# A change to a kernel

A Trainium2 kernel in raw Bass. Each change is traced through the code before it is run; then its result is given, and at the end why.

## The inputs

The reference program's inputs, by name, type and shape:

~~~text
x: float32 [8, 512, 256]
cond_1024: float32 [8, 256]
mask_BxS_bk1: bool [8, 512]
L0_cond_Wq: float32 [256, 256]
L0_cond_bq: float32 [256]
L0_cond_Wk: float32 [256, 256]
L0_cond_bk: float32 [256]
L0_cond_Wv: float32 [256, 256]
L0_cond_bv: float32 [256]
L0_cond_Wo: float32 [256, 256]
L0_cond_bo: float32 [256]
L0_cond_Wln1: float32 [256, 512]
L0_cond_bln1: float32 [512]
L0_cond_Wln2: float32 [256, 512]
L0_cond_bln2: float32 [512]
L0_cond_W1: float32 [256, 1024]
L0_cond_b1: float32 [1024]
L0_cond_W2: float32 [1024, 256]
L0_cond_b2: float32 [256]
L1_cond_W_mod: float32 [256, 1536]
L1_cond_b_mod: float32 [1536]
L1_cond_W_qkv: float32 [256, 3072]
L1_cond_W_out: float32 [1024, 256]
L1_cond_b_out: float32 [256]
L1_cond_W1: float32 [256, 1024]
L1_cond_b1: float32 [1024]
L1_cond_W2: float32 [1024, 256]
L1_cond_b2: float32 [256]
L2_cond_qkv_w: float32 [768, 256]
L2_cond_qkv_b: float32 [768]
L2_cond_proj_w: float32 [256, 256]
L2_cond_proj_b: float32 [256]
L2_cond_fc1_w: float32 [1024, 256]
L2_cond_fc1_b: float32 [1024]
L2_cond_fc2_w: float32 [256, 1024]
L2_cond_fc2_b: float32 [256]
L2_cond_ada_w: float32 [1536, 256]
L2_cond_ada_b: float32 [1536]
L3_cond_norm1_w: float32 [256]
L3_cond_norm1_b: float32 [256]
L3_cond_norm2_w: float32 [256]
L3_cond_norm2_b: float32 [256]
L3_cond_adaln1_W: float32 [256, 768]
L3_cond_adaln1_b: float32 [768]
L3_cond_adaln2_W: float32 [256, 768]
L3_cond_adaln2_b: float32 [768]
L3_cond_in_proj_W: float32 [256, 1024]
L3_cond_conv_w: float32 [512, 1, 4]
L3_cond_conv_b: float32 [512]
L3_cond_x_proj_W: float32 [512, 80]
L3_cond_dt_proj_W: float32 [16, 512]
L3_cond_dt_proj_b: float32 [512]
L3_cond_A_log: float32 [512, 32]
L3_cond_Dp: float32 [512]
L3_cond_out_proj_W: float32 [512, 256]
L3_cond_w1: float32 [256, 384]
L3_cond_w2: float32 [256, 384]
L3_cond_w3: float32 [384, 256]
~~~

## The kernel

This version passes the check below. Parts that the changes do not touch are left out, as marked.

~~~python
import concourse.bass as bass
from concourse import mybir
import math
from contextlib import ExitStack
from dataclasses import dataclass
FP32 = mybir.dt.float32
FP32R = mybir.dt.float32r
BF16 = mybir.dt.bfloat16
U8 = mybir.dt.uint8
ALU = mybir.AluOpType
ACT = mybir.ActivationFunctionType
AX = mybir.AxisListType
P = 128
B, T, D = 8, 512, 256
KEPT = 2
# ... lines 16 to 18 left out
GH = 4
# ... lines 20 to 25 left out
HD = 16
# ... lines 27 to 29 left out
DI = 2 * D
IC = DI // P
NS = 32
DTR = D // 16
NJ = 2
HB = P // NJ
DTL = NS
# ... lines 37 to 41 left out
class Semaphores:
# ... lines 43 to 47 left out
        self.each, self.batch = dict(each), 0
        self.lacking = dict(lacking)
    def __getitem__(self, name):
        return self.of[name]
# ... lines 52 to 58 stand in the diff
        self.region = {name: n for n, (_, _, names) in enumerate(regions) for name in names.split()}
        self.next = [start for start, _, _ in regions]
        self.end = [end for _, end, _ in regions]
    def __call__(self, name, shape, dt):
# ... lines 63 to 66 left out
        assert self.next[n] <= self.end[n], (self.tag, name, self.next[n], self.end[n])
# ... lines 68 to 71 left out
class First:
    S: object
    load: object
# ... lines 75 to 77 left out
    scaled: object
# ... lines 79 to 81 left out
    scale: int
# ... lines 83 to 110 left out
    def modulate(self, nc, act, c, of):
# ... lines 112 to 114 left out
        nc.scalar.activation(self.hT[:, c, :], of, ACT.Identity, bias=self.cur[:, self.shift + c:self.shift + c + 1],
                             scale=self.cur[:, self.scale + c:self.scale + c + 1]).then_inc(self.S["hT"], 1)
# ... lines 117 to 123 left out
class Norm:
    def __init__(self, sb, S, ident, half, eps):
        self.S, self.ident, self.half, self.eps = S, ident, half, eps
# ... lines 127 to 135 left out
        S = self.S
# ... lines 137 to 141 left out
    def scaled(self, nc, dve, x, n):
        S = self.S
        dve.wait_ge(*S.at("rstd", n + 1))
        if n or S.batch:
            dve.wait_ge(*S.at("hT_filled", DC * n))
        for t in range(TT):
            nc.vector.tensor_scalar(self.xn[:, t, :], x[:, t, :], self.mv[:, n, t, 0:1], self.rs[:, n, t:t + 1],
                                    ALU.subtract, ALU.mult).then_inc(S["xn"], 1)
    def gpsimd(self, nc, pool, n):
        S = self.S
# ... lines 152 to 157 left out
        S = self.S
# ... lines 159 to 164 left out
    def scalar(self, nc, act, n, banks, hT, cur, scale, shift):
        S = self.S
        for c in range(DC):
            act.wait_ge(*S.at("hT_filled", DC * n + c + 1))
            nc.scalar.activation(hT[:, c, :], banks[c], ACT.Identity, bias=cur[:, shift + c:shift + c + 1],
                                 scale=cur[:, scale + c:scale + c + 1]).then_inc(S["hT"], 1)
class NormAhead:
    def __init__(self, norm, consts, sb, hT, mod0, n_mod, scale, shift):
        self.norm, self.x, self.mod, self.hT = norm, consts["x"], consts["mod"], hT
        self.mod0, self.n_mod, self.scale, self.shift = mod0, n_mod, scale, shift
# ... lines 175 to 180 left out
    def scaled(self, nc, dve, b, n):
        self.norm.scaled(nc, dve, self.of(b), n)
# ... lines 183 to 191 left out
    def first(self, nc, banks):
# ... lines 193 to 208 left out
        self.S, self.mod, self.columns = S, mod, columns
        self.rows = sb("gate_rows", [P, len(columns), D], FP32)
        self.dram = nc.dram_tensor(f"{tag}_gates_dram", (B, len(columns), D), FP32, kind="Internal").ap()
# ... lines 212 to 223 left out
def residual(nc, dve, S, banks, bias, gate, tmp, x_b, n, filled):
    steps = (bias is not None) + (gate is not None) + 1
# ... lines 226 to 237 left out
    dve.wait_ge(*S.at("res", 2 * steps * (n + 1)))
AHEAD_AT = 5
def mlp_tensor(nc, pe, S, banks, hT, w1, w2, g, norm, ahead=None):
# ... lines 241 to 255 left out
    for t in range(TT):
# ... lines 257 to 259 left out
        if t % 2:
            last.then_inc(S["down_filled"], 1)
# ... lines 262 to 267 left out
class Modulation:
    FIRST, REST = range(0, MOD1), range(MOD1, MODS)
    def __init__(self, nc, consts, io, sb, banks):
# ... lines 271 to 280 left out
        sem = nc.alloc_semaphore
# ... lines 282 to 372 left out
def narrow_attention_layer(nc, consts, io, tag, mod0, eps, masked, spill, pool_of, regions):
# ... lines 374 to 398 left out
    if True:
        sb = Arena(nc, tag, regions)
# ... lines 401 to 424 left out
        scratch = nc.dram_tensor(f"{tag}_parts_dram", (DC, 2, P, SPLIT, T), BF16, kind="Internal").ap()
# ... lines 426 to 431 left out
        S = Semaphores(pool_of, LN_SEMS + [
            "load", "ones", "ones_in", "late", "cur", "gate_out", "gate_rows", "qk_filled", "v_filled", "qk", "part1", "rest", "part2",
            "part3", "v", "parts_out0", "parts_out1", "parts_out2", "parts_out3", "stacks0", "stacks1", "valid_in",
            "mask_in", "max_filled", "max_taken", "max_high", "max_low", "max_turned", "max_rows", "st_filled",
            "exp", "av", "oT", "turned", "rec", "normed", "oT_norm", "y_filled", "res", "up_filled", "gelu",
            "down_filled", "mlp_out", "mlp_res"], {
# ... lines 438 to 451 left out
        LOADS, LATE = 6, 5 + 2 * GH
        def load(sp):
            for to, of in ((wq, "wq"), (wk, "wk"), (wv, "wv")):
                sp.dma_start(to[:, :, :], io[tag + of].rearrange("(c p) n -> p c n", p=P)).then_inc(S["load"], 16)
            sp.dma_start(bqk[:, 0:DC], io[tag + "bq"]).then_inc(S["load"], 16)
            sp.dma_start(bqk[:, DC:2 * DC], io[tag + "bk"]).then_inc(S["load"], 16)
            sp.dma_start(bv[:, :], io[tag + "bv"].unsqueeze(0).broadcast_to([P, D])).then_inc(S["load"], 16)
        def late_sync(sp):
            for to, of in ((w1, "w1"), (w2, "w2")):
                sp.dma_start(to[:, :, :], io[tag + of].rearrange("(c p) n -> p c n", p=P)).then_inc(S["late"], 16)
            for to, of in ((bo, "bo"), (b2, "b2")):
                sp.dma_start(to[:, :], io[tag + of].unsqueeze(0).broadcast_to([P, D])).then_inc(S["late"], 16)
            sp.dma_start(b1[:, :], io[tag + "b1"]).then_inc(S["late"], 16)
# ... lines 465 to 467 left out
            for j in range(GH):
                for k in range(2):
                    row = (2 * j + k) * HD
                    sp.dma_start(wo[row:row + HD, :, :], wo_v[j, k]).then_inc(S["late"], 16)
        def valid_sync(sp, b):
            if masked:
                sp.dma_start(pm[:, :], io["valid"][bass.ds(b, 1), :].broadcast_to([P, T])).then_inc(S["valid_in"], 16)
# ... lines 475 to 602 left out
        def first_tensor_project(pe):
            pe.wait_ge(*S.at("load", 16 * LOADS))
# ... lines 605 to 621 left out
        def first_vector_stats(dve):
            dve.wait_ge(*S.at("load", 16 * LOADS))
# ... lines 624 to 658 left out
        first = First(
# ... lines 660 to 861 left out
        def scalar_batch(act, b, F):
# ... lines 863 to 866 left out
            for n in range(0, TILES, 2):
# ... lines 868 to 870 left out
                nc.scalar.activation(probs[:, n % SLOTS:n % SLOTS + 2, :], pair(n), ACT.Exp,
                                     scale=float(HD) ** -0.5).then_inc(S["exp"], 1)
# ... lines 873 to 905 left out
            if more:
                for k in range(2):
                    act.wait_ge(*S.at("down_filled", k + 1))
# ... lines 909 to 912 left out
        def tensor_batch(pe, b, F):
# ... lines 914 to 959 left out
            if b == 0:
                pe.wait_ge(*S.at("late", 16 * LATE))
# ... lines 962 to 1008 left out
            for t in range(TT):
                for j in range(MC):
# ... lines 1011 to 1013 left out
                    if t % 2 and j == MC - 1:
                        last.then_inc(S["down_filled"], 1)
# ... lines 1016 to 1056 left out
def wide_attention_layer(nc, consts, io, tag, mod0, eps, pool_of, regions):
# ... lines 1058 to 1060 left out
    PAIRS = H // 2
    UNITS = PAIRS * TT
# ... lines 1063 to 1066 left out
    LEAD_PAIRS = 2
# ... lines 1068 to 1073 left out
    if True:
        sb = Arena(nc, tag, regions)
# ... lines 1076 to 1092 left out
        S = Semaphores(pool_of, LN_SEMS + [
            "load", "late", "cur", "gate_out", "gate_rows", "proj_filled", "proj", "st_filled", "neg_max", "exp", "rec",
            "normed", "tr_filled0", "tr_filled1", "probs_T0", "probs_T1", "av", "oT", "y_filled", "res", "up_filled",
            "gelu", "down_filled"], {
            "cur_ahead": 1, "stats": 2 * TT, "aggr": 2 * TT, "var_eps": 2, "rstd": 2, "xn": 2 * TT, "hT_filled": 2 * DC,
            "hT": 2 * DC, "cur": 1, "gate_rows": 16, "proj_filled": PROJ, "proj": PROJ,
# ... lines 1099 to 1106 left out
        QK, TR, PV, PROJ_BANK = 0, 4, 6, 7
        UP_BANKS = (2, 3, 4, 5)
        def load(sp):
            for to, of in ((wq, "wq"), (wk, "wk"), (wv, "wv")):
                sp.dma_start(to[:, :, :], io[tag + of].rearrange("(c p) n -> p c n", p=P)).then_inc(S["load"], 16)
        def late_sync(sp):
            for to, of in ((wo, "wo"), (w1, "w1"), (w2, "w2")):
                sp.dma_start(to[:, :, :], io[tag + of].rearrange("(c p) n -> p c n", p=P)).then_inc(S["late"], 16)
            for to, of in ((bo, "bo"), (b2, "b2")):
                sp.dma_start(to[:, :], io[tag + of].unsqueeze(0).broadcast_to([P, D])).then_inc(S["late"], 16)
            sp.dma_start(b1[:, :], io[tag + "b1"]).then_inc(S["late"], 16)
        def project(pair, which, to):
# ... lines 1119 to 1123 left out
            else:
                both = slice(pair // 2 * 2 * P, (pair // 2 + 1) * 2 * P)
# ... lines 1126 to 1147 left out
        def take_max(u):
            both = psum[:, QK + 2 * (u % 2):QK + 2 * (u % 2) + 2, :]
# ... lines 1150 to 1163 left out
        def first_tensor_project(pe):
            pe.wait_ge(*S.at("load", 16 * 3))
# ... lines 1166 to 1193 left out
        first = First(
# ... lines 1195 to 1199 left out
        pair_of = lambda m: (m // 3 + LEAD_PAIRS) % PAIRS
# ... lines 1201 to 1284 left out
        def scalar_batch(act, b, F):
# ... lines 1286 to 1295 left out
            for u in range(UNITS):
# ... lines 1297 to 1309 left out
                if u in AHEAD_AT_UNIT and more:
# ... lines 1311 to 1313 left out
                    nc.scalar.activation(hT[:, c, :], bank[PROJ_BANK], ACT.Identity,
                                         bias=ahead.cur[:, shift1 + c:shift1 + c + 1],
                                         scale=ahead.cur[:, scale1 + c:scale1 + c + 1]).then_inc(S["hT"], 1)
# ... lines 1317 to 1342 left out
        def tensor_batch(pe, b, F):
# ... lines 1344 to 1405 left out
            for u in range(0, UNITS, 2):
                both = (u, u + 1)
# ... lines 1408 to 1424 left out
            if b == 0:
                pe.wait_ge(*S.at("late", 16 * 6))
# ... lines 1427 to 1448 left out
            if more:
                pe.wait_ge(*S.at("proj", PROJ - 2))
                project(pair_of(PROJ - 1), (PROJ - 1) % 3, proj_bank(PROJ - 1))
# ... lines 1452 to 1476 left out
            for t in range(TT):
                for j in range(MC):
# ... lines 1479 to 1481 left out
                    if t % 2 and j == MC - 1:
                        last.then_inc(S["down_filled"], 1)
# ... lines 1484 to 1518 left out
        return first, body
def mamba_layer(nc, consts, io, tag, mod0, eps, spilled, store, store_half, pool_of, regions):
    ident, ones, mod, x = consts["ident"], consts["ones"], consts["mod"], consts["x"]
    shift1, scale1, gate1, shift2, scale2, gate2 = (k * DC for k in range(6))
    n_mod = 6 * DC
    PAD = TAPS - 1
# ... lines 1525 to 1535 stand in the diff
    pool_scaled = lambda groups: sum(pool_ops(k) for k in range(2, min(groups + 1, 2 * GROUPS))) \
        + (pool_ops(0) + pool_ops(1) if groups == UNITS // IC else 0)
# ... lines 1538 to 1544 stand in the diff
    ROWS = DTL + 2 * NS
    dt_rows = (slice(0, DTL), slice(2 * NS, 2 * NS + DTL))
    c_rows = (slice(DTL, DTL + NS), slice(0, NS))
    b_rows = (slice(DTL + NS, DTL + 2 * NS), slice(NS, 2 * NS))
# ... lines 1549 to 1556 stand in the diff
        xpw = sb("xproj", [P, IC, DTL + ROWS], FP32)
        dtw = sb("dtw", [ROWS, DI], FP32)
        wout = sb("wout", [P, IC, D], FP32)
        w1, w2 = sb("w1", [P, DC, HID], FP32), sb("w2", [P, DC, HID], FP32)
# ... lines 1561 to 1563 left out
        a_neg = sb("a_neg", [P, GROUPS, IC, 2], FP32)
# ... lines 1565 to 1568 left out
        dtx_T = sb("dtx_T", [P, 2, TT, DI], FP32)
        b_T = sb("b_T", [P, 2, TT, NS], FP32)
        dt_rep = sb("dt_rep", [P, 2, IC, 2, T], FP32)
        mid_st, mid_mv = sb("mid_stats", [P, TT, 6], FP32), sb("mid_mean_var", [P, TT, 2], FP32)
        mid_ve, mid_rs, mid_bias = (sb(n, [P, TT], FP32) for n in ("mid_var_eps", "mid_rstd", "mid_bias"))
        S = Semaphores(pool_of, LN_SEMS + [
            "zeroed", "load", "load_a", "a_neg", "gather", "late", "cur", "gate_out", "gate_rows", "pads", "in_filled", "in_taken", "tap0", "taps", "xs",
            "dc_filled", "dc", "bT_filled", "bT", "c_out", "dt_filled", "dt", "y_first", "y_init", "dtx",
            "dtxT_filled", "dtxT_fwd", "dtxT_back", "zero", "c_rep", "dtxB", "dtxB_pool", "dtxB_vec", "decay", "bx_filled", "scan",
            "hc", "hc_last", "norm_bias", "mlp_add", "y_sum", "y_added", "gated", "y_filled", "res", "up_filled", "tanh", "silu", "prod",
            "down_filled"], {
            "cur_ahead": 1, "stats": 2 * TT, "aggr": 2 * TT, "var_eps": 2, "rstd": 2, "xn": 2 * TT, "hT_filled": 2 * DC,
# ... lines 1581 to 1588 stand in the diff
        s_spill, s_out, x_dram = spilled
        s_dt_rep = [nc.alloc_semaphore(f"{tag}_dt_rep{c}") for c in range(IC)]
        PER_CHUNK = 16 * 2 * NJ
        dt_rep_of = lambda b: PER_CHUNK * (b + 1)
        s_dt_back = nc.alloc_semaphore(f"{tag}_dt_back")
# ... lines 1594 to 1604 left out
        c_dram = nc.dram_tensor(f"{tag}_c_dram", (2, NS, T), FP32, kind="Internal").ap()
# ... lines 1606 to 1608 left out
        dc = sb("dt_and_c", [ROWS, 2, T], FP32)
        gates = Gates(nc, tag, sb, S, mod, [mod0 + gate1, mod0 + gate2])
        tmp = sb("res_tmp", [P, 2, 2, D], FP32)
        x_slot = lambda b: x[:, b % KEPT, :, :]
        hT_mlp = x[:, KEPT + 3, :, :].rearrange("p (c u) d -> p c (u d)", c=DC)
        mlp_tmp = x[:, KEPT + 3, :, :].rearrange("p (k u) d -> p k u d", k=2)
        hid = x[:, KEPT + 4:KEPT + 6, :, :].rearrange("p b t d -> p (b t d)")[:, 0:HC * T].rearrange("p (j t) -> p j t", t=T)
        xp = sb("x_padded", [P, IC, T + 2 * PAD], FP32)
# ... lines 1617 to 1623 stand in the diff
        hc_rest = sb("hc", [P, HCS - 3, 2, T], FP32)
        def hc_of(i):
            n = i % HCS
            if n >= 3:
                return hc_rest[:, n - 3, :, :]
            return x[:, KEPT + n, :, :].rearrange("p (s u) d -> p s (u d)", s=2)
        def zero_gpsimd(pool):
            nc.gpsimd.memset(xpw[:, :, :], 0.0).then_inc(S["zeroed"], 1)
            nc.gpsimd.memset(dtw[:, :], 0.0).then_inc(S["zeroed"], 1)
        def load(sp):
            sp.dma_start(win[:, :, :], io[tag + "win"].rearrange("(c p) n -> p c n", p=P)).then_inc(S["load"], 16)
            sp.dma_start(cw[:, :, :], io[tag + "conv_w"].rearrange("(c p) k -> p c k", p=P)).then_inc(S["load"], 16)
            sp.dma_start(cb[:, :], io[tag + "conv_b"]).then_inc(S["load"], 16)
            xpv = io[tag + "xp"].rearrange("(c p) n -> p c n", p=P)
            sp.wait_ge(*S.at("zeroed", 2))
            sp.dma_start(xpw[:, :, c_rows[0]], xpv[:, :, DTR + NS:DTR + 2 * NS]).then_inc(S["load"], 16)
            sp.dma_start(xpw[:, :, b_rows[0]], xpv[:, :, DTR:DTR + NS]).then_inc(S["load"], 16)
            for w, col in ((0, 0), (1, ROWS)):
                sp.dma_start(xpw[:, :, col:col + DTR], xpv[:, :, 0:DTR]).then_inc(S["load"], 16)
                sp.dma_start(dtw[dt_rows[w].start:dt_rows[w].start + DTR, :], io[tag + "dtw"]).then_inc(S["load"], 16)
        LOADS = 9
        def late_sync(sp):
            for to, of in ((wout, "wout"), (w1, "w1"), (w2, "w2"), (w3, "w3")):
                sp.dma_start(to[:, :, :], io[tag + of].rearrange("(c p) n -> p c n", p=P)).then_inc(S["late"], 16)
# ... lines 1648 to 1650 left out
        def negative_a(act):
            act.wait_ge(*S.at("load_a", 48))
            nc.scalar.activation(a_neg[:, :, :, :], a_neg[:, :, :, :], ACT.Exp).then_inc(S["a_neg"], 1)
            act.wait_ge(*S.at("a_neg", 1))
            nc.scalar.activation(a_neg[:, :, :, :], a_neg[:, :, :, :], ACT.Copy, scale=-1.0).then_inc(S["a_neg"], 1)
# ... lines 1656 to 1663 stand in the diff
                nc.scalar.activation(dtx_B[:, (k + 1) % 2, t, :, j, :],
                                     dtx_T[:, w, t, :].rearrange("p (b d) -> p b d", d=HB), ACT.Copy,
                                     scale=b_T[:, w, t, NJ * g + j:NJ * g + j + 1]).then_inc(S["dtxB"], 1)
        def scale_last(k, ops):
            w, g, _ = split(k * IC)
            for op in ops:
                t, j = op // NJ, op % NJ
                nc.gpsimd.tensor_scalar(dtx_B[:, (k + 1) % 2, t, :, j, :],
                                        dtx_T[:, w, t, :].rearrange("p (b d) -> p b d", d=HB),
                                        b_T[:, w, t, NJ * g + j:NJ * g + j + 1], 1.0,
                                        ALU.mult, ALU.mult).then_inc(S["dtxB_pool"], 1)
        def scale_first(dve):
            w, g, _ = split(0)
            for op in range(VEC_OPS):
                t, j = op // NJ, op % NJ
                nc.vector.tensor_scalar(dtx_B[:, 1, t, :, j, :], dtx_T[:, w, t, :].rearrange("p (b d) -> p b d", d=HB),
                                        b_T[:, w, t, NJ * g + j:NJ * g + j + 1], None,
                                        ALU.mult).then_inc(S["dtxB_vec"], 1)
# ... lines 1682 to 1689 stand in the diff
            k, c = i // IC, i % IC
            for s in range(2):
                for t in range(TT):
# ... lines 1693 to 1695 left out
            last.then_inc(S["bx_filled"], 1)
        def between_sync(sp):
# ... lines 1698 to 1700 left out
            for c in range(IC):
                sp.wait_ge(*S.at("dt", c + 1))
                for s in range(2):
                    for j in range(NJ):
                        sp.dma_start(dt_rep[half(j), 0, c, s, :], dt_all[half(s), c, 0, :]).then_inc(s_dt_rep[c], 16)
            sp.wait_ge(*S.at("c_out", 32))
        def back_sync(sp):
            for c in range(IC):
                for s in range(2):
                    for j in range(NJ):
                        sp.dma_start(dt_rep[half(j), 1, c, s, :], dt_all[half(s), c, 1, :]).then_inc(s_dt_back, 16)
# ... lines 1712 to 1726 left out
        def tail_vector(dve, x_end):
# ... lines 1728 to 1752 left out
            residual(nc, dve, S, bank[0:2], None, gates.rows[:, 1, :], mlp_tmp, x_end, 1, "down_filled")
        def tail_scalar(act):
# ... lines 1755 to 1757 left out
            def take_rows(k):
                for c in range(DC):
                    act.wait_ge(*S.at("hT_filled", DC * k + c + 1))
                    nc.scalar.activation(hT_mlp[:, c, cols(k)], bank[c][:, cols(k)], ACT.Identity,
                                         bias=cur[:, shift2 + c:shift2 + c + 1],
                                         scale=cur[:, scale2 + c:scale2 + c + 1]).then_inc(S["hT"], 1)
# ... lines 1764 to 1774 left out
        def tail_tensor(pe):
# ... lines 1776 to 1801 left out
            for k in range(2):
# ... lines 1803 to 1808 left out
                last.then_inc(S["down_filled"], 1)
        def between_gpsimd(pool, end, begin):
# ... lines 1811 to 1813 left out
            if begin and end:
                pool.wait_ge(*S.at("scan", UNITS))
                pads(pool)
            if end:
# ... lines 1818 to 1828 stand in the diff
            dve.wait_ge(*S.at("pads", 2))
            for c in chunks:
                for j in range(1, TAPS):
# ... lines 1832 to 1839 left out
        def between_vector(dve, x_end, nxt, gate):
            end, begin = x_end is not None, nxt < B
            if begin and end:
# ... lines 1843 to 1848 left out
            elif end:
# ... lines 1850 to 1858 left out
            def take_back(c):
                dve.wait_ge(*S.at("dtxT_filled", 2 * c + 2))
                nc.vector.tensor_copy(dtx_T[:, 1, :, c * P:(c + 1) * P],
                                      dtxT_bank(c, 1).rearrange("p (t d) -> p t d", t=TT)).then_inc(S["dtxT_back"], 1)
# ... lines 1863 to 1867 left out
            if end:
# ... lines 1869 to 1874 left out
            if end:
                norm.scaled(nc, dve, x_end, 1)
            y_init(2)
            y_init(3)
            if end:
# ... lines 1880 to 1895 left out
            dve.wait_ge(*S.at("dtxT_fwd", IC))
# ... lines 1897 to 1904 left out
        def take_x(act, banks, scanned=False):
            act.wait_ge(*S.at("pads", 2))
            for c in range(IC):
# ... lines 1908 to 1913 left out
                for w in range(2):
                    src = xp[:, c, 0:T] if w == 0 else xp[:, c, T + 2 * PAD - 1:2 * PAD - 1:-1]
                    nc.scalar.activation(xs[:, c, w, :], src, ACT.Identity, bias=cb[:, c:c + 1],
                                         scale=cw[:, c, 0:1]).then_inc(S["tap0"], 1)
        def between_scalar(act, end, begin, nxt):
            if begin and end:
# ... lines 1920 to 1922 left out
            elif end:
# ... lines 1924 to 1928 left out
            def y_first(c):
                act.wait_ge(*S.at("xs", 2 * (c + 1)))
                if end:
                    act.wait_ge(*S.at("gated", c + 1))
                nc.scalar.activation(y[:, c, :], xs[:, c, 0, :], ACT.Copy,
                                     scale=dp[:, c:c + 1]).then_inc(S["y_first"], 1)
# ... lines 1935 to 1942 left out
            def take_forward(c):
                act.wait_ge(*S.at("dtxT_filled", 2 * c + 1))
                nc.scalar.activation(dtx_T[:, 0, :, c * P:(c + 1) * P],
                                     dtxT_bank(c, 0).rearrange("p (t d) -> p t d", t=TT),
                                     ACT.Copy).then_inc(S["dtxT_fwd"], 1)
# ... lines 1948 to 1959 left out
            for w in range(2):
                act.wait_ge(*S.at("dc_filled", w + 1))
                nc.scalar.activation(dc[:, w, :], bank[DC_BANKS[w]][0:ROWS, :], ACT.Copy).then_inc(S["dc"], 1)
# ... lines 1963 to 1966 left out
            if not end:
                negative_a(act)
            first_decay(act, 0, nxt)
            take_forward(2)
            take_forward(3)
# ... lines 1972 to 1977 stand in the diff
                first_decay(act, i, nxt)
            if end:
                tanh_up(act, 0, 0)
        def tanh_up(act, j, behind):
            act.wait_ge(*S.at("up_filled", j + 1 - behind))
            nc.scalar.activation(hid[:, j, :], bank[UP_BANKS[j][0]], ACT.Tanh, scale=0.5).then_inc(S["tanh"], 1)
        def first_decay(act, i, b):
            act.wait_ge(s_dt_rep[split(i)[2]], dt_rep_of(b))
# ... lines 1986 to 1993 left out
        def between_tensor(pe, end, begin):
            if end:
# ... lines 1996 to 2002 left out
                        last.then_inc(S["y_filled"], 1)
            if not begin:
                tail_tensor(pe)
# ... lines 2006 to 2011 stand in the diff
                    if c == IC - 1:
                        last.then_inc(S["dc_filled"], 1)
            def project_dt(c):
# ... lines 2015 to 2017 left out
                if c == 2 and end:
# ... lines 2019 to 2021 left out
                for w in range(2):
                    last = nc.tensor.matmul(dt_banks(c)[:, w, :], dtw[dt_rows[w], c * P:(c + 1) * P],
                                            dc[dt_rows[w], w, :], start=True, stop=True)
                last.then_inc(S["dt_filled"], 1)
            def fill_dtx_T(c):
# ... lines 2027 to 2029 left out
                else:
                    pe.wait_ge(*S.at("dtxT_fwd", c - 1))
                    pe.wait_ge(*S.at("dtxT_back", c - 1))
                for w in range(2):
# ... lines 2034 to 2036 left out
                    last.then_inc(S["dtxT_filled"], 1)
            def first_fill(i):
                pe.wait_ge(*S.at("dtxB", scaled(UNITS // IC) if end else OPS - pool_ops(0) - VEC_OPS))
                pe.wait_ge(*S.at("dtxB_pool", pool_scaled(UNITS // IC) - pool_ops(1) if end else pool_ops(0)))
                pe.wait_ge(*S.at("dtxB_vec", VEC_OPS))
# ... lines 2042 to 2047 left out
            if end:
# ... lines 2049 to 2061 left out
            if end:
# ... lines 2063 to 2065 left out
            if end:
                up_half(pe, 0, 1).then_inc(S["up_filled"], 1)
            fill_dtx_T(3)
            if end:
                pe.wait_ge(*S.at("dtxT_fwd", IC))
                pe.wait_ge(*S.at("dtxT_back", IC))
                up_half(pe, 1, 0)
            first_fill(0)
            pe.wait_ge(*S.at("dtxT_fwd", IC))
            pe.wait_ge(*S.at("dtxT_back", IC))
            first_fill(1)
            if end:
# ... lines 2078 to 2086 left out
        def mlp_step(pe, i):
# ... lines 2088 to 2097 left out
            if i == 5:
# ... lines 2099 to 2102 left out
                last.then_inc(S["down_filled"], 1)
                down(pe, 2, 2)
            if i == 6:
                for j in range(HC):
                    last = down(pe, 3, j)
                last.then_inc(S["down_filled"], 1)
        FIRST_BANKS = (7, 6, 0, 1)
        def first_sync(sp):
# ... lines 2111 to 2116 stand in the diff
            pe.wait_ge(*S.at("hT", DC))
            for m in range(IC):
                project_in(pe, m, FIRST_BANKS)
        def first_vector_end(dve):
# ... lines 2121 to 2125 left out
        first = First(
            S=S, load=load, sync=first_sync, rstd=lambda pool: norm.gpsimd(nc, pool, 0),
            stats=lambda dve: ahead.stats(nc, dve, 0, 0), scaled=lambda dve: ahead.scaled(nc, dve, 0, 0),
            xn=norm.xn, hT=hT, cur=ahead.cur, scale=scale1, shift=shift1,
# ... lines 2130 to 2135 left out
        def sync_batch(sp, b):
            begin, x_of_b = about(b)
            if S.batch:
                sp.wait_ge(*S.at("dtxT_filled", 0))
            for k in range(UNITS // IC):
# ... lines 2141 to 2148 left out
                w, g, _ = split(k * IC)
                if k >= CS:
                    sp.wait_ge(*S.at("hc", IC * (k - CS + 1)))
                for j in range(NJ):
                    sp.dma_start(c_rep[half(j), k % CS, :],
                                 c_dram[w, NJ * g + j, :].unsqueeze(0).broadcast_to([HB, T]))\
                        .then_inc(S["c_rep"], 16)
                if k == 0:
                    back_sync(sp)
                if k == CS - 1 and b == 0:
                    late_sync(sp)
# ... lines 2160 to 2165 stand in the diff
                    sp.wait_ge(*S.at("res", 2 * RES_STEPS + RES_STEPS * (k + 1)))
                    store_half(sp, b, k)
        def gpsimd_batch(pool, b):
            begin, x_of_b = about(b)
            for i in range(UNITS - 1):
                k = i // IC + 1
                if i % IC == 0 and 2 <= k < UNITS // IC:
                    pool.wait_ge(*S.at("bx_filled", IC * (k - 1) - FILLED))
                    scale_last(k, (OPS - pool_ops(k),))
                if i % IC == 1 and 2 <= k < UNITS // IC and pool_ops(k) == 2:
                    scale_last(k, (OPS - 1,))
                if i % IC == 0:
                    pool.wait_ge(*S.at("c_rep", 16 * NJ * (i // IC + 1)))
# ... lines 2179 to 2181 left out
                    pool.wait_ge(s_dt_back, dt_back_of(b))
                if i in ADD_AT and S.batch:
                    k = ADD_AT.index(i)
                    x_half = x_slot(b - 1)[:, 2 * k:2 * k + 2, :]
# ... lines 2186 to 2191 stand in the diff
                    pool.wait_ge(*S.at("y_sum", i - HCS + 1))
                pool.wait_ge(*S.at("scan", i + 1))
                nc.gpsimd.tensor_tensor(hc_of(i), h[:, i % HS, :, :], c_of(i),
# ... lines 2195 to 2213 left out
            between_gpsimd(pool, True, begin)
        def vector_batch(dve, b):
            begin, x_of_b = about(b)
# ... lines 2217 to 2230 stand in the diff
                nc.vector.tensor_tensor(sz[:, c, :], y_psum[:, c, :], sz[:, c, :], ALU.mult).then_inc(S["gated"], 1)
            for i in range(UNITS):
                scan_unit(i)
                w, g, c = split(i)
                if i in PRODUCTS_AFTER and S.batch:
                    mlp_products(dve, PRODUCTS_AFTER.index(i), HC)
                if i in RESIDUAL_AFTER and S.batch:
                    k = RESIDUAL_AFTER.index(i)
                    dve.wait_ge(*S.at("down_filled", k - 1))
# ... lines 2240 to 2242 left out
                if i == STATS_AFTER and begin:
                    if b + 1 >= KEPT:
                        dve.wait_ge(s_x_in, 16 * (b + 2 - KEPT))
# ... lines 2246 to 2250 left out
                if i == UNITS - 1:
                    dve.wait_ge(*S.at("scan", UNITS))
                    dve.wait_ge(*S.at("c_rep", 16 * NJ * (UNITS // IC)))
                    dve.wait_ge(*S.at("y_sum", UNITS - HCS))
                    nc.vector.tensor_tensor(hc_of(i), h[:, i % HS, :, :], c_of(i),
                                            ALU.mult).then_inc(S["hc_last"], 1)
            between_vector(dve, x_of_b, b + 1, gate)
        def scalar_batch(act, b):
            begin, x_of_b = about(b)
            def scales(q):
                k, c = q // IC, q % IC
                if c == 0 and k >= 2:
# ... lines 2263 to 2287 stand in the diff
            between_scalar(act, True, begin, b + 1)
        def tensor_batch(pe, b):
            begin, x_of_b = about(b)
            def fill(i):
                k, c = i // IC, i % IC
                if c == 0 and k:
                    pe.wait_ge(*S.at("dtxB", scaled(k)))
                    pe.wait_ge(*S.at("dtxB_pool", pool_scaled(k)))
                if i >= 2:
                    pe.wait_ge(*S.at("scan", i - 1))
                fill_bx(i)
            def y_sum(i):
                w, g, c = split(i)
# ... lines 2301 to 2306 left out
                for s in range(2):
                    row = hc_of(i)[:, s, :] if w == 0 else hc_of(i)[:, s, ::-1]
                    last = nc.tensor.matmul(y_psum[half(s), c, :], gather[:, :], row,
                                            start=(w == 0 and g == 0), stop=(w == 1 and g == GROUPS - 1))
# ... lines 2311 to 2316 left out
            for i in range(UNITS):
                if FILLED <= i + 1 < UNITS:
# ... lines 2319 to 2323 left out
                if i == UNITS - 1 and begin:
                    pe.wait_ge(*S.at("scan", UNITS - 1))
# ... lines 2326 to 2337 left out
            if begin:
                pe.wait_ge(*S.at("scan", UNITS))
                project_in(pe, 2)
                project_in(pe, 3)
            if b == 0:
                pe.wait_ge(*S.at("late", 16 * 4))
# ... lines 2344 to 2374 left out
_INPUTS = {
# ... lines 2376 to 2398 left out
    "l3_win": lambda a: a["L3_cond_in_proj_W"], "l3_conv_w": lambda a: a["L3_cond_conv_w"].reshape(DI, TAPS),
# ... lines 2400 to 2407 left out
def _by_group(a_log):
    a = a_log.reshape(IC, 2, HB, NS // NJ, NJ)
    return a.transpose(4, 2, 3, 0, 1).reshape(P, NS // NJ * IC * 2)
# ... lines 2411 to 2415 left out
REGIONS0 = [(BASE, 186528, "wq wk wv wo w1 w2 bqk bv bo b2 b1 cur qk parts q_stack k_stack v_and_ones row_max max_rows probs oT "
                        "max_cols rec o_by_query o_normed"),
            (186528, END, "g res_tmp ln_stats ln_mean_var ln_var_eps ln_rstd ln_xn hT hT_mlp cur_ahead")]
# ... lines 2419 to 2442 left out
REGIONS3 = [
    (51744, 81440, "silu_z y w1 w2 w3 wout"),
    (81440, 81536, "conv_w conv_b"),
    (81536, 93824, "win xproj dtw"),
    (93824, 126592, "dt_rep"),
# ... lines 2448 to 2453 stand in the diff
    (180128, 196512, "dt"),
    (196544, 229312, "dtx_B"),
    (196544, 212928, "res_tmp"),
# ... lines 2457 to 2460 left out
def program(nc, io, out):
    for name, dt, rows in (("valid", FP32, B), ("valid16", BF16, B), ("bar16", BF16, B), ("ones16", BF16, 1)):
        io[name] = nc.dram_tensor(f"{name}_dram", (rows, T), dt, kind="Internal").ap()
    with ExitStack() as ctx:
        sb = lambda n, s, d: ctx.enter_context(nc.sbuf_tensor(n, s, d))
# ... lines 2466 to 2470 left out
        consts["psum"] = ctx.enter_context(nc.psum_tensor("psum", [P, 8, T], FP32))
        s_spill, s_out = nc.alloc_semaphore("spill"), nc.alloc_semaphore("out")
        x_dram = nc.dram_tensor("x_dram", (B, P, TT, D), FP32, kind="Internal").ap()
# ... lines 2474 to 2478 left out
        def store(sp, b):
            sp.dma_start(out[b].rearrange("(t p) d -> p t d", p=P), consts["x"][:, b % KEPT, :, :]).then_inc(s_out, 16)
        def store_half(sp, b, k):
            sp.dma_start(out[b].rearrange("(t p) d -> p t d", p=P)[:, 2 * k:2 * k + 2, :],
                         consts["x"][:, b % KEPT, 2 * k:2 * k + 2, :]).then_inc(s_out, 16)
# ... lines 2484 to 2494 left out
def kernel(**inputs):
# ... lines 2496 to 2501 left out
    for name, lay in _INPUTS.items():
        a = np.ascontiguousarray(lay(given))
        arrays[f"in_{name}"] = a
        io[name] = nc.dram_tensor(f"in_{name}", a.shape, mybir.dt.from_np(a.dtype), kind="ExternalInput").ap()
    out = nc.dram_tensor("out_x", (B, T, D), FP32, kind="ExternalOutput").ap()
# ... lines 2507 to 2509 left out
~~~

## The check

Each version is built for the chip and then run in the instruction-level simulator with its race detector on. The run must end, and the outputs must be finite and agree with the reference within bounds. A version can fail by a data race, a semaphore race, a deadlock, NaN or inf, wrong values, a read of memory that it has not written, or a refusal by the build. The simulator fills memory that was never written with NaN and refuses most reads of bytes that still belong to an earlier tile.

## Change 1, to the kernel above

~~~diff
--- before.py
+++ after.py
@@ -52,7 +52,7 @@
     def at(self, name, n):
         lacking = self.lacking.get(name, 0) if self.batch == B - 1 else 0
         return self.of[name], self.batch * self.each.get(name, 0) - lacking + n
-BASE, END = 51744, 229344
+X_BASE, BASE, END = 16512, 51744, 229344
 class Arena:
     def __init__(self, nc, tag, regions):
         self.nc, self.tag = nc, tag
@@ -1525,11 +1525,16 @@
     GROUPS = NS // NJ
     UNITS = 2 * GROUPS * IC
     OPS = TT * NJ
-    DECAYS, HS, HCS, CS = 3, 3, 7, 4
+    HS, HCS, CS = 3, 7, 4
     PAIRS_AHEAD = 6
+    CYCLE = 2 * IC
+    PAIRED = 2
+    SINGLE = PAIRED * CYCLE
+    DECAYS_AT = {-3: ((0, 0), (0, 1)), -2: ((1, 0),), -1: ((1, 1), (2, 0)), 0: ((2, 1),), 1: ((3, 0),), 2: ((3, 1),)}
+    SCALES_AT = {0: (0, 1), 1: (2, 3), 2: (4, 5, 6), 3: (0, 1, 2), 4: (3, 4, 5, 6)}
     RES_STEPS = 2
     ADDED_AT = tuple(range(4 * IC, 8 * IC, IC))
-    pool_ops = lambda k: {0: 2, 1: 4}.get(k, 1 + k % 2)
+    pool_ops = lambda k: {0: 2, 1: 4}.get(k, 1)
     VEC_OPS = 3
     scaled = lambda groups: sum(OPS - pool_ops(k % (2 * GROUPS)) for k in range(1, groups + 1)) \
         - (VEC_OPS if groups == UNITS // IC else 0)
@@ -1538,7 +1543,9 @@
     PRODUCTS_AFTER, RESIDUAL_AFTER, ADD_AT, STORE_AT, ROWS_FIRST_AT = (0, 1, 4), (6, 7), (8, 9), 3, 10
     BEHIND, CATCH_UP = 7, 80
     FILLED = 2
-    DECAYED = DECAYS - 1
+    DECAYED = 2
+    decayed = lambda i: 2 * (i + 1) if i < SINGLE else 2 * SINGLE + 2 * IC * (i // CYCLE - PAIRED) + 2 * (i % IC + 1)
+    ZEROED, ZEROED_LATE = 2, 1
     STATS_AFTER, BIAS_AFTER, COLUMNS_AFTER, SCALED_AFTER = UNITS // 2, UNITS // 2 + 4, UNITS - 4, UNITS - 4
     CUR_AFTER = UNITS // 4
     SKEW = 2
@@ -1549,8 +1556,7 @@
     x_cols = (slice(0, ROWS), slice(DTL, DTL + ROWS))
     half = lambda k: slice(HB * k, HB * (k + 1))
     def split(i):
-        w, g, c = i // (GROUPS * IC), i // IC % GROUPS, i % IC
-        return w, g, c
+        return i // IC % 2, i // (2 * IC), i % IC
     if True:
         sb = Arena(nc, tag, regions)
         win = sb("win", [P, DC, 2 * DI], FP32)
@@ -1581,8 +1587,8 @@
             "hT": 2 * DC, "cur": 1, "gate_rows": 16, "pads": 2, "in_filled": 2 * IC,
             "in_taken": 2 * IC, "tap0": 2 * IC, "taps": 2 * (TAPS - 1) * IC, "xs": 2 * IC, "dc_filled": 2, "dc": 2,
             "bT_filled": 1, "bT": 1, "c_out": 32, "dt_filled": IC, "dt": IC, "y_first": IC, "y_init": IC, "dtx": IC,
-            "dtxT_filled": 2 * IC, "dtxT_fwd": IC, "dtxT_back": IC, "dtxB_vec": VEC_OPS, "zero": 1, "c_rep": 16 * NJ * UNITS // IC,
-            "dtxB": scaled(UNITS // IC), "dtxB_pool": pool_scaled(UNITS // IC), "decay": 2 * UNITS, "bx_filled": UNITS,
+            "dtxT_filled": 2 * IC, "dtxT_fwd": IC, "dtxT_back": IC, "dtxB_vec": VEC_OPS, "zero": ZEROED + ZEROED_LATE, "c_rep": 16 * NJ * UNITS // IC,
+            "dtxB": scaled(UNITS // IC), "dtxB_pool": pool_scaled(UNITS // IC), "decay": decayed(UNITS - 1), "bx_filled": UNITS,
             "scan": UNITS, "hc": UNITS - 1, "hc_last": 1, "norm_bias": 2, "y_sum": UNITS, "y_added": IC, "gated": IC, "y_filled": 2,
             "res": 2 * RES_STEPS + 2, "mlp_add": 2, "up_filled": HC, "tanh": HC, "silu": HC, "prod": HC, "down_filled": 2})
         s_x_in = nc.alloc_semaphore(f"{tag}_x_in")
@@ -1617,7 +1623,27 @@
         xs = sb("xs", [P, IC, 2, T], FP32)
         dt_all = sb("dt", [P, IC, 2, T], FP32)
         dtx_B = sb("dtx_B", [P, 2, TT, IC * 2, NJ, HB], FP32)
-        decay = sb("decay", [P, DECAYS, 2, T], FP32)
+        room = sb("room", [P, (END - X_BASE) // 4], FP32)
+        at = lambda address: (address - X_BASE) // 4
+        SLOT = 2 * T
+        W_AT = at(89728)
+        x_at = lambda n: (KEPT + n) * SLOT
+        fwd_slots = (x_at(4), x_at(3), W_AT, x_at(4))
+        back_slots = tuple(at(147136) + n * SLOT for n in range(IC - 1)) + (x_at(5),)
+        single_slots = back_slots[0:IC - 1] + (W_AT,)
+        starts = lambda first, n: room[:, first:first + n * SLOT].rearrange("p (n t) -> p n t", t=T)[:, :, 0:1]
+        xpw_dram = nc.dram_tensor(f"{tag}_xpw_dram", (P, IC, DTL + ROWS), FP32, kind="Internal").ap()
+        dtw_dram = nc.dram_tensor(f"{tag}_dtw_dram", (ROWS, DI), FP32, kind="Internal").ap()
+        s_saved, s_back_in = nc.alloc_semaphore(f"{tag}_saved"), nc.alloc_semaphore(f"{tag}_back_in")
+        def slot_of(i):
+            w, g, c = split(i)
+            return single_slots[c] if i < SINGLE else (fwd_slots, back_slots)[w][c]
+        def decay_of(i):
+            return room[:, slot_of(i):slot_of(i) + SLOT]
+        def pair_of(c, s):
+            low, high = sorted((fwd_slots[c], back_slots[c]))
+            both = bass.AP(room[:, :].tensor, low + s * T + 1, [[(END - X_BASE) // 4, P], [high - low, 2], [1, T - 1]])
+            return both, low == fwd_slots[c]
         c_rep = sb("c_rep", [P, CS, T], FP32)
         h_buf = sb("h", [P, HS * 2 * T + SKEW], FP32)
         h = h_buf[:, SKEW:].rearrange("p (r s t) -> p r s t", r=HS, s=2)
@@ -1656,8 +1682,10 @@
             act.wait_ge(*S.at("a_neg", 2))
         def scale_pair(q):
             k, c = q // IC, q % IC
+            scale_ops(k, (2 * c, 2 * c + 1))
+        def scale_ops(k, ops):
             w, g, _ = split(k * IC)
-            for op in (2 * c, 2 * c + 1):
+            for op in ops:
                 if op >= OPS - pool_ops(k) or k == 0 and op < VEC_OPS:
                     continue
                 t, j = op // NJ, op % NJ
@@ -1682,8 +1710,12 @@
         def decay_unit(i):
             w, g, c = split(i)
             for s in range(2):
-                nc.scalar.activation(decay[:, i % DECAYS, s, 1:T], dt_rep[:, w, c, s, 1:T], ACT.Exp,
+                nc.scalar.activation(decay_of(i)[:, s * T + 1:(s + 1) * T], dt_rep[:, w, c, s, 1:T], ACT.Exp,
                                      scale=a_neg[:, g, c, s:s + 1]).then_inc(S["decay"], 1)
+        def decay_pair(g, c, s):
+            both, forward_first = pair_of(c, s)
+            steps = dt_rep[:, :, c, s, 1:T] if forward_first else dt_rep[:, ::-1, c, s, 1:T]
+            nc.scalar.activation(both, steps, ACT.Exp, scale=a_neg[:, g, c, s:s + 1]).then_inc(S["decay"], 1)
         def c_of(i):
             return c_rep[:, i // IC % CS, :].unsqueeze(1).broadcast_to([P, 2, T])
         def fill_bx(i):
@@ -1818,11 +1850,15 @@
                 norm.gpsimd(nc, pool, 1 if begin else 0)
             if begin:
                 pool.wait_ge(*S.at("taps", 2 * (TAPS - 1) * IC))
-                nc.gpsimd.memset(decay[:, :, :, 0:1], 0.0).then_inc(S["zero"], 1)
+                nc.gpsimd.memset(starts(back_slots[0], IC - 1), 0.0).then_inc(S["zero"], 1)
                 pool.wait_ge(*S.at("bT", 1))
                 pool.wait_ge(*S.at("dtxT_fwd", IC))
+                pool.wait_ge(*S.at("dtxT_back", IC))
                 pool.wait_ge(*S.at("hT", (2 if end else 1) * DC))
                 pool.wait_ge(*S.at("c_out", 32))
+                if not end:
+                    pool.wait_ge(s_saved, 32)
+                nc.gpsimd.memset(starts(W_AT, 1), 0.0).then_inc(S["zero"], 1)
                 scale_last(0, range(OPS - pool_ops(0), OPS))
                 scale_last(1, range(OPS - pool_ops(1), OPS))
         def convolve(dve, chunks=range(IC)):
@@ -1972,6 +2008,7 @@
             act.wait_ge(*S.at("c_out", 32))
             act.wait_ge(*S.at("bT", 1))
             act.wait_ge(*S.at("dtxT_fwd", IC))
+            act.wait_ge(*S.at("dtxT_back", IC))
             for q in range(IC):
                 scale_pair(q)
             for i in range(1, DECAYED):
@@ -2006,6 +2043,8 @@
                 return
             def project_x(c):
                 pe.wait_ge(*S.at("xs", 2 * (c + 1)))
+                if end and c == 0:
+                    pe.wait_ge(s_back_in, 32 * (S.batch + 1))
                 for w in range(2):
                     last = nc.tensor.matmul(bank[DC_BANKS[w]][0:ROWS, :], xpw[:, c, x_cols[w]], xs[:, c, w, :],
                                             start=(c == 0), stop=(c == IC - 1))
@@ -2111,6 +2150,9 @@
             sp.dma_start(dtb[:, :], io[tag + "dtb"]).then_inc(S["load_a"], 16)
             sp.dma_start(dp[:, :], io[tag + "dp"]).then_inc(S["load_a"], 16)
             sp.dma_start(a_neg[:, :, :, :].rearrange("p g c s -> p (g c s)"), io[tag + "alog"]).then_inc(S["load_a"], 16)
+            sp.wait_ge(*S.at("load", 16 * LOADS))
+            sp.dma_start(xpw_dram, xpw[:, :, :]).then_inc(s_saved, 16)
+            sp.dma_start(dtw_dram, dtw[:, :]).then_inc(s_saved, 16)
             between_sync(sp)
         def first_tensor_project(pe):
             pe.wait_ge(*S.at("load", 16 * LOADS))
@@ -2160,6 +2202,9 @@
                     gates.columns_out(sp)
                 sp.wait_ge(*S.at("c_rep", 16 * NJ * (k + 1)))
             if begin:
+                sp.wait_ge(*S.at("scan", UNITS - IC - 1))
+                sp.dma_start(xpw[:, :, :], xpw_dram).then_inc(s_back_in, 16)
+                sp.dma_start(dtw[:, :], dtw_dram).then_inc(s_back_in, 16)
                 between_sync(sp)
             else:
                 for k in range(2):
@@ -2186,6 +2231,10 @@
                     pool.wait_ge(*S.at("res", k - 1))
                     nc.gpsimd.tensor_tensor(x_half, x_half, mlp_tmp[:, k, :, :], ALU.add).then_inc(S["mlp_add"], 1)
                     pool.wait_ge(*S.at("mlp_add", k - 1))
+                if i == ADD_AT[-1] + 1:
+                    if S.batch:
+                        pool.wait_ge(*S.at("down_filled", 0))
+                    nc.gpsimd.memset(starts(x_at(3), 3), 0.0).then_inc(S["zero"], 1)
                 if i == 0 and b == 0:
                     pool.wait_ge(s_spill, 16 * (B - KEPT))
                 if i >= HCS:
@@ -2217,14 +2266,16 @@
             def scan_unit(i):
                 if i == 0 and S.batch:
                     dve.wait_ge(*S.at("zero", 0))
+                if i == SINGLE:
+                    dve.wait_ge(*S.at("zero", ZEROED_LATE))
                 if i >= FILLED or S.batch:
                     dve.wait_ge(*S.at("bx_filled", i + 1 - FILLED))
                 if i >= DECAYED or S.batch:
-                    dve.wait_ge(*S.at("decay", 2 * (i + 1 - DECAYED)))
+                    dve.wait_ge(*S.at("decay", decayed(i) - 2 * DECAYED))
                 if i >= HS:
                     dve.wait_ge(*S.at("hc", i - HS + 1))
                 both = lambda part: part.rearrange("p s t -> p (s t)")
-                nc.vector.tensor_tensor_scan(both(h[:, i % HS, :, :]), both(decay[:, i % DECAYS, :, :]),
+                nc.vector.tensor_tensor_scan(both(h[:, i % HS, :, :]), decay_of(i),
                                              both(bx_psum(i)), 0.0, ALU.mult, ALU.add).then_inc(S["scan"], 1)
             def gate(c):
                 dve.wait_ge(*S.at("y_sum", UNITS - IC + c + 1))
@@ -2263,25 +2314,43 @@
                     act.wait_ge(*S.at("bx_filled", IC * (k - 1) - FILLED))
                 scale_pair(q)
             def decays(i):
-                if i >= DECAYS:
-                    act.wait_ge(*S.at("scan", i - DECAYS + 1))
+                if i >= IC:
+                    act.wait_ge(*S.at("scan", i - IC + 1))
                 if i < IC:
                     act.wait_ge(s_dt_rep[i], dt_rep_of(b))
-                if i == UNITS // 2:
+                if i == IC:
                     act.wait_ge(s_dt_back, dt_back_of(b))
                 decay_unit(i)
+            def pairs(g, r):
+                for c, s in DECAYS_AT.get(r, ()):
+                    if g == PAIRED and c == 0:
+                        act.wait_ge(*S.at("zero", ZEROED_LATE))
+                    late = c == IC - 1 or g == PAIRED and c == IC - 2
+                    act.wait_ge(*S.at("scan", CYCLE * g + c - (2 if late else IC - 1)))
+                    decay_pair(g, c, s)
+            def scales_by_cycle(g, r):
+                k = 2 * g + 1 if r < 3 else 2 * g + 2
+                if r in SCALES_AT and 2 * PAIRED <= k < UNITS // IC:
+                    if SCALES_AT[r][0] == 0:
+                        act.wait_ge(*S.at("bx_filled", IC * (k - 1) - FILLED))
+                    scale_ops(k, SCALES_AT[r])
             for q in range(IC, PAIRS_AHEAD):
                 scales(q)
             for i in range(UNITS):
                 if i in PRODUCTS_AFTER[1:] and S.batch:
                     tanh_up(act, PRODUCTS_AFTER.index(i), HC)
-                if i + DECAYED < UNITS:
+                if i + DECAYED < SINGLE:
                     decays(i + DECAYED)
-                if i + PAIRS_AHEAD < UNITS:
+                if i + PAIRS_AHEAD < SINGLE:
                     scales(i + PAIRS_AHEAD)
+                g, r = (i + 3) // CYCLE, (i + 3) % CYCLE - 3
+                if PAIRED <= g < GROUPS:
+                    pairs(g, r)
+                scales_by_cycle(g, r)
                 if i == SCALED_AFTER and begin:
                     act.wait_ge(*S.at("norm_bias", 2))
                     act.wait_ge(*S.at("bx_filled", UNITS - IC - FILLED))
+                    act.wait_ge(*S.at("scan", UNITS - CYCLE + 1))
                     for t in range(TT):
                         nc.scalar.activation(norm.xn[:, t, :], x_slot(b + 1)[:, t, :], ACT.Identity,
                                              bias=mid_bias[:, t:t + 1], scale=mid_rs[:, t:t + 1]).then_inc(S["xn"], 1)
@@ -2448,6 +2517,7 @@
     (126592, 147104, "c_rep h"),
     (126592, 142976, "xs"),
     (147136, 159424, "decay"),
+    (X_BASE, END, "room"),
     (147136, 159424, "x_padded"),
     (159424, 180128, "dtx_T b_T gate_rows a_neg gather dtb dp cur mid_stats mid_mean_var mid_var_eps mid_rstd mid_bias"),
     (180128, 196512, "hc"),
~~~

### Trace

1. Hunks in order.
- `X_BASE = 16512` added.
- Constants: `DECAYS` removed; `CYCLE` 8, `PAIRED` 2, `SINGLE` 16, `DECAYS_AT`, `SCALES_AT`; `pool_ops(k)` is 1 for k≥2.
- `decayed(i)`, `ZEROED` 2, `ZEROED_LATE` 1.
- `split`: direction alternates every 4 units.
- Per-batch counts: `zero` 3, `decay` `decayed(127)`.
- `decay` replaced by slots of `room`; DRAM copies of `xpw`/`dtw`; `s_saved`, `s_back_in`; `pair_of`.
- `scale_ops` split out.
- `decay_unit` writes `decay_of(i)`; `decay_pair` new.
- `between_gpsimd`: two memsets, new waits.
- `between_scalar` waits `dtxT_back`.
- `project_x` waits `s_back_in`.
- `first_sync` saves the weights; `sync_batch` restores them.
- `gpsimd_batch`: late memset at i=10.
- `scan_unit`, `decays`, `pairs`, `scales_by_cycle`: new waits and schedule.
- Region `room`, 16512 to 229344.

2. Addresses. `SLOT` is 1024 fp32, 4096 bytes; one batch slot of `x` is TT·D = 1024 elements. `W_AT` covers 89728 to 93824. Region "win xproj dtw" starts at 81536: `win` 8192 bytes to 89728, `xpw` 4·128·4 = 2048, `dtw` 2048, ending at 93824. So `W_AT` is exactly `xpw` plus `dtw`. `back_slots[0:3]` cover 147136 to 159424, the old `decay` bytes shared with `xp`. `x_at(3..5)` are `x` slots 5, 6, 7, which are `hT_mlp`/`mlp_tmp` and `hid`, provided `x` starts at 16512; that allocation is left out. `room` is 212832 bytes and ends at `END`, so the Arena assert holds. Whether an aliasing tensor is accepted depends on `Arena.__call__`, which is left out.

3. Operand legality of `pair_of`. The pattern is `[[53208, P], [high - low, 2], [1, 511]]`. The Trainium skill, "SBUF — State Buffer", states that later dimensions are element steps held in the 16-bit `step_elem`, and that 32768 fails at code generation. Does any step reach that? `at(147136)` = 32656. c=0: 32656 − 6144 = 26512. c=1: 33680 − 5120 = 28560. c=2: 34704 − 18304 = 16400. c=3: 7168 − 6144 = 1024. All are under 32768. The forward slot is the low one in every case, so the reversed `dt_rep` view is never built. Dimension 0 steps one row of `room`.

4. Counts of `decay`. Singles give 32; each of 14 pair groups gives 8; total 144. `decayed(127)` = 32 + 8·13 + 8 = 144. Scan 16 needs `decayed(16)` = 34: pairs (0,0),(0,1) of g=2, issued at i=13 after `decays(15)` (i+2 < 16). The order in `DECAYS_AT` is c0, c1, c2, c3, two each, matching `2 * (i % IC + 1)`. The offset −4 removes the two units that `first_decay` issued before the batch. g=15, r=2 falls at i=122, within range.

5. Counts of `zero`. If the first-phase increments stay in the count, `between_gpsimd` gives 2 and the late memset of batch 0 gives 3. `S.at("zero", 1)` evaluates to 1 at batch 0 unless the earlier increments are shifted. The printed `dve.wait_ge(*S.at("zero", 0))` under `S.batch`, and `decayed(i) - 2 * DECAYED`, suggest that the first-phase increments are counted apart from the batch base. With base 3b counting late(0), two between, late(1): `at("zero",0)` at batch 1 = 3 covers late(0) and both memsets; `at("zero",1)` = 4 is late(1). That reading is consistent; the lines that set the base are left out.

6. Column 0 of `W_AT`. `memset(starts(W_AT, 1))` writes into `xpw` bytes. It follows waits on `dtxT_back` ≥ 4 and `c_out`, hence after `project_x` and `project_dt` have read the weights, and `s_saved` 32 in the first phase. For batch ≥1 scan 0 waits `zero` 0. For batch 0 scan 3 reads `W_AT` column 0 without a printed `zero` wait. Is it ordered? The memset precedes `scale_last(0)` on GpSimd, whose `dtxB_pool` gates `first_fill`; `first_vector_end` is left out. The increment count there was 1 before; if that wait still says 1, the second memset is covered only through the later `dtxB_pool` increment of the same engine. An open risk.

7. First write of the decay into `W_AT`: `decays(3)` at i=1. Scalar has waited on `dtxT_back` in `between_scalar`, so TensorE reads are complete. The save DMA: at batch 0 only the pool waits `s_saved`. Scalar's `decays(3)` waits `s_dt_rep[3]`, whose DMAs were issued on the sync queue after the saves; the Trainium skill, "DMA: Bandwidth & Descriptors", states that completion is not FIFO per issuing engine, so this does not order them. Does another chain close it? Pool waits `s_saved`, then `scale_last(0)` raises `dtxB_pool`, then `first_fill(0)`, then scan 0. In `scalar_batch` at batch 0 before i=1: `scales(4)`, `scales(5)` have k=1, no wait; i=0: `tanh_up` skipped, `decays(2)` waits `s_dt_rep[2]` only, `scales(6)` no wait; `pairs` has g=0; i=1: `decays(3)`, with `i >= IC` false, has no scan wait. The old code waited on scan 1 at unit 3. Scalar's earlier waits (`c_out`, `bT`, `dtxT_fwd`, `dtxT_back`, `dt_filled`) come from TensorE, VectorE, ScalarE itself and DMAs that do not wait on `s_saved`. `between_sync` follows the saves without waiting on `s_saved`. So the save DMAs read `xpw`/`dtw` and `decay_unit(3)` writes 89728+4 onward with no printed edge between them. One other edge is possible in left-out lines (1948 to 1959, 1986 to 1993), but `s_saved` is new and appears only in the pool's wait, and no printed scalar wait depends on pool work after that point. This is an unordered read against write, met in batch 0.

8. Restore. `sp.wait_ge(scan, 123)` covers unit 122 (g=15, w=0, c=2), the last reader of `W_AT`. `project_x` waits 32·(batch+1), met by that batch's two DMAs. Closed.

9. Pair reuse. c=0 waits scan 8g−3: covers unit 8g−4 (back c0) and 8g−5 (forward c3, sharing `x_at(4)`). c=1: 8g−2 covers 8g−3. c=2: 8g−1 covers 8g−2; at g=2 it waits 16, covering unit 15 in `W_AT`. c=3 waits 8g+1, covering unit 8g, which read `x_at(4)`. No cycle: scan 8g needs only c0, issued at r=−3. At g=2, c=0 waits 13, covering single 12 in back slot 0.

10. Late memset of `x` slots 5 to 7 follows the `mlp_add` waits and `down_filled` 0, so `mlp_tmp` and `hid` readers are done. Pool reaches i=10 needing scan 10 only, so no deadlock with the scalar wait at i=13.

11. Scales. `scaled` now uses 7 scalar ops for k≥2. `scales` covers q<16 (k≤3); `scales_by_cycle` covers k=4 (g=1, r=3,4) through 31, ops 0 to 6. The k=4 wait of `bx_filled` 10 matches the old form. Backward `b_T`/`dtx_T` at k=1 are covered by the new `dtxT_back` waits.

12. Weighing. Steps, counts and slot reuse close. The finding of step 7 holds on every schedule as a missing edge: the save DMAs read the weight bytes that ScalarE overwrites with unit 3's decay, in batch 0. Step 6 points to the same class. A refusal over the aliasing tensor is possible but rests on unseen lines. The forecast is a data race.

Verdict before the run: it fails with a data race (chance of passing: 17 in 100).

### Result

The version passed the check. It also gave the right result on a Trainium2 chip.

## Why change 1 passed

A near version read memory that it had not written, or went out of bounds:

~~~text
RuntimeError: Attempt to read data for sbuf tensor l3__room_190 (id: 152) accessed memory that's potentially conflicting with
  - l3__decay_189 (line 68, 
~~~

From that version to this one:

~~~diff
--- before.py
+++ after.py
@@ -1624,5 +1624,4 @@
         dt_all = sb("dt", [P, IC, 2, T], FP32)
         dtx_B = sb("dtx_B", [P, 2, TT, IC * 2, NJ, HB], FP32)
-        decay = sb("decay", [P, IC - 1, 2, T], FP32)
         room = sb("room", [P, (END - X_BASE) // 4], FP32)
         at = lambda address: (address - X_BASE) // 4
@@ -1633,5 +1632,5 @@
         back_slots = tuple(at(147136) + n * SLOT for n in range(IC - 1)) + (x_at(5),)
         single_slots = back_slots[0:IC - 1] + (W_AT,)
-        lent = room[:, W_AT:W_AT + SLOT]
+        starts = lambda first, n: room[:, first:first + n * SLOT].rearrange("p (n t) -> p n t", t=T)[:, :, 0:1]
         xpw_dram = nc.dram_tensor(f"{tag}_xpw_dram", (P, IC, DTL + ROWS), FP32, kind="Internal").ap()
         dtw_dram = nc.dram_tensor(f"{tag}_dtw_dram", (ROWS, DI), FP32, kind="Internal").ap()
@@ -1852,5 +1851,5 @@
             if begin:
                 pool.wait_ge(*S.at("taps", 2 * (TAPS - 1) * IC))
-                nc.gpsimd.memset(decay[:, :, :, 0:1], 0.0).then_inc(S["zero"], 1)
+                nc.gpsimd.memset(starts(back_slots[0], IC - 1), 0.0).then_inc(S["zero"], 1)
                 pool.wait_ge(*S.at("bT", 1))
                 pool.wait_ge(*S.at("dtxT_fwd", IC))
@@ -1860,5 +1859,5 @@
                 if not end:
                     pool.wait_ge(s_saved, 32)
-                nc.gpsimd.memset(lent.rearrange("p (s t) -> p s t", s=2)[:, :, 0:1], 0.0).then_inc(S["zero"], 1)
+                nc.gpsimd.memset(starts(W_AT, 1), 0.0).then_inc(S["zero"], 1)
                 scale_last(0, range(OPS - pool_ops(0), OPS))
                 scale_last(1, range(OPS - pool_ops(1), OPS))
@@ -2236,6 +2235,5 @@
                     if S.batch:
                         pool.wait_ge(*S.at("down_filled", 0))
-                    nc.gpsimd.memset(x[:, KEPT + 3:KEPT + 6, :, :].rearrange("p b (s u) d -> p b s (u d)", s=2)[:, :, :, 0:1],
-                                     0.0).then_inc(S["zero"], 1)
+                    nc.gpsimd.memset(starts(x_at(3), 3), 0.0).then_inc(S["zero"], 1)
                 if i == 0 and b == 0:
                     pool.wait_ge(s_spill, 16 * (B - KEPT))
~~~

`decay_unit` and `decay_pair` write only columns 1 to T−1 of each half slot, while the scan reads all of `decay_of(i)` under the name `room`. Column 0 of each half comes from a memset alone, so that memset has to write under `room`. The rule comes from the check: most reads of bytes that still belong to another tensor are refused.

The near version zeroed those of `back_slots[0:3]` with `memset(decay[:, :, :, 0:1], 0.0)`, a separate tensor over 147136 to 159424. Its message names that pair, `l3__room_190` against `l3__decay_189`; the reader is likely the scan. `memset(starts(back_slots[0], IC - 1), 0.0)` writes the same six columns through `room`. `starts(x_at(3), 3)` does the same for `x` slots 5 to 7, which the near version zeroed under `x`; that is likely the same fault later, not run alone.

The lent weight bytes, 89728 to 93824, are rewritten under `xpw` and `dtw` after `sp.wait_ge(*S.at("scan", UNITS - IC - 1))`, and `project_x` waits on `s_back_in`. The save is completed inside the first phase by `pool.wait_ge(s_saved, 32)`. That phase likely ends before batch 0 starts, through lines left out.

The trace in hindsight. Step 7 decided the forecast: "This is an unordered read against write, met in batch 0." It assumed that batch 0 runs on from the first phase with only printed waits between them. The printed guards point the other way: `if i == 0 and S.batch`, `if i >= FILLED or S.batch` and `if i >= DECAYED or S.batch` let scan 0 of batch 0 skip every wait on first-phase work, and step 5 itself inferred that the first-phase increments are counted apart from the batch base. That also answers step 6's "open risk"; the passing version shows neither fault.

Step 7 also read the DMA page too widely. The Trainium skill, "DMA: Bandwidth & Descriptors", says that on one engine's queue an earlier descriptor has finished reading when a later one completes. The saves (128 and 96 partitions) and the `dt_rep` copies (64) all use 16 engines, and the hazard was a read.

No step checked the name under which `back_slots` column 0 is written. The numbers of steps 2 to 4 recount correctly.

To carry over. When buffers move into an aliasing tensor, check that every byte a reader covers, memset columns included, is written under the reader's name. Before calling a first-batch access unordered, check whether the existing first-batch waits are skipped on purpose, which can signal a phase boundary.
